# A change to a kernel

A Trainium2 kernel in raw Bass. Each change is traced through the code before it is run; then its result is given, and at the end why.

## The inputs

From the reference program:

~~~python
kernel_name = 'mk_flamingo_gated_d4_seqx_r8_44be9b'
~~~

The reference program's inputs, by name, type and shape:

~~~text
x: float32 [16, 64, 128]
ctx_1024: float32 [16, 64, 128]
mask_SxS2_bk0: bool [64, 64]
g_xattn: float32 [4]
g_ffn: float32 [4]
L0_xattn_igate_w: float32 [8, 384]
L0_xattn_igate_b: float32 [8]
L0_xattn_fgate_w: float32 [8, 384]
L0_xattn_fgate_b: float32 [8]
L0_xattn_ln_scale: float32 [128]
L0_ffn_gate_w1: float32 [128, 128]
L0_ffn_gate_b1: float32 [128]
L0_ffn_gate_w2: float32 [8, 128]
L0_ffn_gate_b2: float32 [8]
L0_ffn_W1: float32 [512, 128]
L0_ffn_b1: float32 [512]
L0_ffn_W2: float32 [128, 512]
L0_ffn_b2: float32 [128]
L0_ffn_TW1: float32 [8, 512, 128]
L0_ffn_Tb1: float32 [8, 512]
L0_ffn_TW2: float32 [8, 128, 512]
L0_ffn_Tb2: float32 [8, 128]
L1_xattn_w_q: float32 [128, 128]
L1_xattn_w_k: float32 [128, 128]
L1_xattn_w_v: float32 [128, 128]
L1_xattn_w_o: float32 [128, 128]
L1_xattn_b_o: float32 [128]
L1_ffn_Wg: float32 [128, 8]
L1_ffn_bg: float32 [8]
L1_ffn_W1: float32 [8, 128, 128]
L1_ffn_b1: float32 [8, 128]
L1_ffn_W2: float32 [8, 128, 128]
L1_ffn_b2: float32 [8, 128]
L2_xattn_Wq: float32 [128, 1024]
L2_xattn_Wkv: float32 [128, 2048]
L2_xattn_Wout: float32 [1024, 128]
L2_xattn_bout: float32 [128]
L2_ffn_W_in: float32 [128, 512]
L2_ffn_b_in: float32 [512]
L2_ffn_W_out: float32 [512, 128]
L2_ffn_b_out: float32 [128]
L3_xattn_Wq: float32 [128, 16, 8]
L3_xattn_Wk: float32 [128, 4, 8]
L3_xattn_Wv: float32 [128, 4, 8]
L3_xattn_Wo: float32 [32, 128]
L3_ffn_U1: float32 [128, 32]
L3_ffn_V1: float32 [32, 512]
L3_ffn_b1: float32 [512]
L3_ffn_U2: float32 [512, 32]
L3_ffn_V2: float32 [32, 128]
L3_ffn_b2: float32 [128]
~~~

## The kernel

This version passes the check below. Parts that the changes do not touch are left out, as marked.

~~~python
import concourse.bass as bass
from concourse import mybir
from contextlib import ExitStack
from collections import namedtuple
P = 128
B, S, D = 16, 64, 128
N = B * S
NT = N // P
TB = P // S
NG = NT // 2
GB = 2 * TB
GN = 2 * P
LN_EPS = 1e-5
CONST = {}
_at = 0
for _name, _w in (("ident", 128), ("eye64", 64), ("cumsum", 128), ("sameb", 128), ("causal", 64),
                  ("head0", 8), ("head1", 16), ("head3", 4), ("pair0", 128), ("pair1", 128), ("parity", 2), ("rank", 8)):
# ... lines 18 to 96 stand in the diff
    kind, *i = step
    two = [(kind, *i, 0), (kind, *i, 1)]
    return {
        "lnA": [], "lnB": [("ln", *i)], "gates": [("gates", *i)], "cs": [("cs", *i)],
        "sc0": [("arow", *i)], "s0": [("s0", *i)], "c0": [("ct0", *i)], "o0": [("o0", *i)],
        "gate": [("h0", *i)], "gmix": [("gb0", *i), ("gtok", *i), ("mb1", *i)],
        "up0": [("up0", *i)], "dn0": two,
        "kv1": [("k1", *i), ("v1", *i)], "q1": [("q1", *i)],
        "sc1": two, "pt1": two, "o1": [("o1", *i)], "ot1": [("ot1", *i)], "y1": [("y1", *i)],
        "lg": [("lg", *i)], "oh": [("oh", *i), ("yb", *i)], "h1": [("h1", *i)], "y1f": two,
        "qkv2": [(w, *i, j) for w in ("q2", "k2", "v2") for j in range(2)],
        "sc2": two, "pt2": two, "o2": two, "y2": [("y2", *i)],
        "wq": [("wt",)], "amax": [("amT", *i), ("amB", *i)], "h2": [("h2", *i)], "y2f": [("y2f", *i)],
        "kv3": [("k3", *i), ("v3", *i)], "q3": [("q3", *i)], "sc3": [("sc3", *i)], "pt3": [("pt3", *i)],
        "o3": [("o3", *i)], "ot3": [("ot3", *i)], "y3": [("y3", *i)],
        "p3": [("p3", *i)], "h3": [("h3", *i)], "qq3": [("qq3", *i)], "y3f": [("y3f", *i)],
    }[kind]
SLOT = {use: n for n, use in enumerate(u for s in SCHEDULE for u in psum_groups(s))}
LAST_USES = {0: lambda g: [], 1: lambda g: [("dn0", g, 2, 0), ("dn0", g, 2, 1)], 2: lambda g: [("y1", g)],
             3: lambda g: [("y1f", g, 1, 0), ("y1f", g, 1, 1)], 4: lambda g: [("y2", 2 * g), ("y2", 2 * g + 1)],
             5: lambda g: [("y2f", g)], 6: lambda g: [("y3", g)], 7: lambda g: [("y3f", g)]}
WITH_BIAS = {2: 0, 4: 1, 5: 2, 7: 3}
def nth(kind, *i):
    here = PLACE[(kind, *i)]
    return sum(1 for s in SCHEDULE[:here + 1] if s[0] == kind)
# ... lines 122 to 124 left out
SOFTMAX = ring("sc1", "sc2", "sc3")
XB_ORDER = [(s[1], s[2]) for s in SCHEDULE if s[0] == "lnB" and s[1] in WITH_BIAS]
LN_ORDER = [(s[1], s[2]) for s in SCHEDULE if s[0] == "lnB"]
SUBLAYER = {"y1": 2, "y2": 4, "y2f": 5, "y3f": 7}
def program(nc, T, out):
# ... lines 130 to 134 left out
    N_AUX = 2
    ctx = ExitStack()
    with ctx:
# ... lines 138 to 141 left out
        x = sb("x", NT, D)
# ... lines 143 to 152 left out
        aux = sb("aux", N_AUX, 8 * S)
# ... lines 154 to 161 left out
        stats = sb("stats", NT, 6)
        mv = sb("mv", NT, 2)
        rstd = sb("rstd", NT)
# ... lines 165 to 172 left out
        gates = sb("gates", NT, 16)
        lf = sb("lf", NT, 8)
        lf2 = sb("lf2", NT, 8)
        cs = sb("cs", NT, 8)
        a_in = sb("a_in", NT, 8)
        adiag = sb("adiag", 2, 8, S)
        dmax = sb("dmax", NT, 8)
        expm = sb("expm", NT, 8)
# ... lines 181 to 193 left out
        g9 = sb("g9", NG, GB)
        g9tok = sb("g9tok", 2, GN)
        g_tok = sb("g_tok", NT, 8)
        mb1 = sb("mb1", NG, 4, GB)
# ... lines 198 to 210 left out
        onehot = sb("onehot", NT, 8)
        oh_gated = sb("oh_gated", NT, 8)
# ... lines 213 to 230 left out
        hid2 = wide[:, :, :, :].rearrange("p r e n -> p (r e n)").rearrange("p (g c n) -> p g c n", g=NG, c=4)
        v3x = v1x[:, :, :, :].rearrange("p r h c -> p (r h) c")[:, 0:NG * GB * 2, :].rearrange("p (g h) c -> p g h c", g=NG)
# ... lines 233 to 253 left out
        Events = namedtuple("Events", (
# ... lines 255 to 258 left out
            "absf_ready", "logsig_ready", "logf_ready", "adiag_ready", "kx0_ready", "kx_ready", "v0x_ready",
            "decay_shifted", "decay_exp", "expm_in", "expm_done", "h0_var", "h0_rstd",
            "hmean_ready", "g9_ready", "xg_ready", "hid0_ready", "shifted", "exp_done",
            "probs_ready", "onehot_ready", "hid_q_ready", "xq_ready", "am_col_ready", "am_one_ready", "w_ready", "wqs_ready",
        ))
        ev = Events(*[sem(n) for n in Events._fields])
# ... lines 265 to 268 left out
        def evacuated(eng, *use):
            eng.wait_ge(bank_free[SLOT[use] % 8], SLOT[use] // 8 + 1)
        def free(*use):
            return bank_free[SLOT[use] % 8]
        def x_updated(eng, L, g):
            if L == 0:
                eng.wait_ge(ev.x_with_l0, nth("o0", g))
# ... lines 276 to 292 left out
        def _(sp):
# ... lines 294 to 326 left out
            for i, name in enumerate(("L1_xattn_b_o", "L2_xattn_bout", "L2_ffn_b_out", "L3_ffn_b2")):
                load(bias_g[:, i, :], T[name].partition_broadcast(P), ev.load_bias)
            for i, w in enumerate(("L1_wqT", "L1_wkT", "L1_wvT", "L1_woT")):
# ... lines 330 to 339 left out
            written(sp, "dn0", NG - 1, 2, 1)
# ... lines 341 to 354 left out
            for g in range(NG):
                x_updated(sp, 7, g)
                sp.dma_start(out[cols(g), :].rearrange("(t p) d -> p t d", p=P), x[:, 2 * g:2 * g + 2, :]).then_inc(ev.stored, 16)
            sp.wait_ge(ev.stored, 16 * NG)
        @block.gpsimd
        def _(pool):
            G.memset(half_neg[:, :], -0.5).then_inc(ev.pool_step, 1)
            pool.wait_ge(ev.pool_step, 1)
            def lnA(L, g):
                a = 2 * g
                pool.wait_ge(ev.ln_stats, nth("lnA", L, g))
                G.tensor_tensor(rstd[:, a:a + 2], mv[:, a:a + 2, 1], half_neg[:, :], ALU.pow).then_inc(ev.rstd_ready, 1)
            def lnB(L, g):
                if L in WITH_BIAS:
                    a = 2 * g
                    pool.wait_ge(ev.bias_ready, 1)
                    pool.wait_ge(ev.xn_ready, nth("lnB", L, g))
                    G.tensor_tensor(x[:, a:a + 2, :], x[:, a:a + 2, :], bias_g[:, WITH_BIAS[L], :].unsqueeze(1).to_broadcast([P, 2, D]),
                                    ALU.add).then_inc(ev.xb_ready, 1)
            def sc0(t):
                evacuated(pool, "cs", t // 2)
                if t >= 2:
                    written(pool, "arow", t - 2)
                G.tensor_tensor(adiag[:, t % 2, :, :], a_in[:, t, :].unsqueeze(2).to_broadcast([P, 8, S]),
                                const("eye64").unsqueeze(1).to_broadcast([P, 8, S]), ALU.mult).then_inc(ev.adiag_ready, 1)
# ... lines 380 to 382 left out
                ring_wait(pool, KX, N_KX, KX_USE, ("sc0", t))
                for b in range(TB):
                    c0 = (TB * t + b) * S
                    last = G.tensor_tensor(kx[:, kx_slot(("sc0", t)), b, 0:8, :], ctxT[:, c0:c0 + S].unsqueeze(1).to_broadcast([P, 8, S]),
                                           const("head0").unsqueeze(2).to_broadcast([P, 8, S]), ALU.mult)
                last.then_inc(ev.kx0_ready, 1)
                if t >= 4:
                    written(pool, "o0", (t - 4) // 2)
# ... lines 391 to 393 left out
                last.then_inc(ev.v0x_ready, 1)
            def o0(g):
                pool.wait_ge(ev.h0_var, g + 1)
                G.tensor_tensor(mrs[:, :], mstat[:, :, 1], half_neg[:, :], ALU.pow).then_inc(ev.h0_rstd, 1)
            parts = {"lnA": lnA, "lnB": lnB, "sc0": sc0, "o0": o0}
# ... lines 399 to 403 left out
        def _(act):
            n_step = [0]
            def step(ins):
                n_step[0] += 1
                ins.then_inc(ev.act_step, 1)
                act.wait_ge(ev.act_step, n_step[0])
            def copy_out(dst, use, src, scale=1.0):
                A.activation(dst, src, ACT.Copy, scale=scale).then_inc(free(*use), 1)
            def lnB(L, g):
                written(act, "ln", L, g)
                copy_out(xnT[:, cols(g)], ("ln", L, g), bank("ln", L, g)[:, 0:GN])
            def gates_(g):
                a = 2 * g
                act.wait_ge(ev.absf_ready, g + 1)
                step(A.activation(lf2[:, a:a + 2, :], lf[:, a:a + 2, :], ACT.Exp, scale=-1.0))
                A.activation(lf[:, a:a + 2, :], lf2[:, a:a + 2, :], ACT.Ln, bias=1.0).then_inc(ev.logsig_ready, 1)
            def sc0(t):
                act.wait_ge(ev.decay_shifted, t + 1)
                A.activation(aux[:, t % N_AUX, :], aux[:, t % N_AUX, :], ACT.Exp).then_inc(ev.decay_exp, 1)
                if t % 2:
                    act.wait_ge(ev.expm_in, t // 2 + 1)
                    A.activation(expm[:, t - 1:t + 1, :], expm[:, t - 1:t + 1, :], ACT.Exp, scale=-1.0).then_inc(ev.expm_done, 1)
            def c0(t):
                written(act, "ct0", t)
                ring_wait(act, PROBS_T, N_PROBS_T, PROBS_T_USE, ("c0", t))
                copy_out(probsT[:, probsT_slot(("c0", t)), 0:512], ("ct0", t), bank("ct0", t)[:, :])
            def gate(g):
                written(act, "h0", g)
                A.activation(hr[:, g % 2, :], bank("h0", g)[:, 0:GN], ACT.Relu, bias=gb1[:, :]).then_inc(free("h0", g), 1)
            def up0(g, c):
                evacuated(act, "up0", g, c)
                h = hid0[:, 2 * c:2 * c + 2, :]
                A.activation(h, h, ACT.Gelu_apprx_tanh).then_inc(ev.hid0_ready, 1)
            def kv1(g):
                written(act, "k1", g)
                copy_out(kT[:, cols(g)], ("k1", g), bank("k1", g)[:, 0:GN])
            def q1(g):
                written(act, "q1", g)
                copy_out(qT[:, cols(g)], ("q1", g), bank("q1", g)[:, 0:GN], scale=8.0 ** -0.5)
            def softmax_exp(kind, t, width):
                if kind == "sc3":
                    act.wait_ge(ev.shifted, nth("sc3", t))
# ... lines 446 to 450 left out
            def pt(kind, i, uses):
                for j, use in enumerate(uses):
# ... lines 453 to 461 left out
            def h1(g, i):
                written(act, "h1", g, i)
                if g >= 1:
                    written(act, "y1f", g - 1, 1, 1)
                for j in range(2):
                    e = 2 * i + j
                    last = A.activation(hid1[:, e, :], bank("h1", g, i)[:, j * GN:(j + 1) * GN], ACT.Gelu, bias=l1_b1[:, e:e + 1])
                last.then_inc(free("h1", g, i), 1)
            def qkv(t):
                if t == 0:
                    act.wait_ge(ev.v0x_ready, NT)
                else:
                    written(act, "sc2", t - 1, 1)
                for w, name in enumerate(("q2", "k2", "v2")):
                    for j in range(2):
                        written(act, name, t, j)
                        if w == 2 and t >= 2:
                            written(act, "o2", t - 2, 1)
                        copy_out((v2[:, t % 2, :] if w == 2 else qk2[:, w, :])[:, 512 * j:512 * j + 512], (name, t, j), bank(name, t, j)[:, :],
                                 scale=0.125 if w == 0 else 1.0)
            def o2(t):
                for j in range(2):
                    written(act, "o2", t, j)
                    if j == 0 and t >= 1:
                        written(act, "y2", t - 1)
                    copy_out(oT2[:, 4 * j:4 * j + 4, :], ("o2", t, j), bank("o2", t, j)[:, :].rearrange("p (c n) -> p c n", c=4))
            def hidden(kind, g, c, func, bias):
# ... lines 489 to 492 left out
                last.then_inc(free(*use), 1)
# ... lines 494 to 496 left out
            parts = {
                "lnB": lnB, "gates": gates_, "sc0": sc0, "c0": c0, "gate": gate, "up0": up0,
                "kv1": kv1, "q1": q1, "sc1": lambda t: softmax_exp("sc1", t, 1024),
                "pt1": lambda t: pt("pt1", t, [("pt1", t, 0), ("pt1", t, 1)]),
                "ot1": lambda g: ot("ot1", g, P, "y1"),
                "h1": h1, "qkv2": qkv, "sc2": lambda t: softmax_exp("sc2", t, 1024),
                "pt2": lambda t: pt("pt2", t, [("pt2", t, 0), ("pt2", t, 1)]),
                "o2": o2, "h2": lambda g, c: hidden("h2", g, c, ACT.Gelu, l2_bin),
                "kv3": lambda g: rows32(kT[0:32, cols(g)], ("k3", g)),
                "q3": lambda g: rows32(qT[0:32, cols(g)], ("q3", g), scale=8.0 ** -0.5),
                "sc3": lambda t: softmax_exp("sc3", t, 256),
                "pt3": lambda g: pt("pt3", g, [("pt3", g)]),
                "ot3": lambda g: ot("ot3", g, 32, "y3"),
                "p3": lambda g: rows32(kT[0:32, cols(g)], ("p3", g)),
                "h3": lambda g, c: hidden("h3", g, c, ACT.Gelu_apprx_tanh, l3_b1),
                "qq3": lambda g: rows32(qT[0:32, cols(g)], ("qq3", g)),
# ... lines 513 to 515 left out
            seen = set()
            loads = {"gate": (ev.load_l0f, 176), "h1": (ev.load_l1f, 96), "h2": (ev.load_l2f, 48), "h3": (ev.load_l3f, 80)}
# ... lines 518 to 524 left out
        def _(v):
# ... lines 526 to 536 left out
            def lnA(L, g):
# ... lines 538 to 542 left out
                s0 = mark(V.bn_stats(stats[:, a, :], x[:, a, :]))
                s1 = mark(V.bn_stats(stats[:, a + 1, :], x[:, a + 1, :]))
                need(s0)
# ... lines 546 to 549 left out
            def lnB(L, g):
                v.wait_ge(ev.rstd_ready, nth("lnA", L, g))
# ... lines 552 to 557 left out
                if L == 5:
                    v.wait_ge(ev.xn_ready, nth("lnB", L, g))
                    mark(V.tensor_reduce(am_part[:, 0, g:g + 1], xn[:, k % 2, :, :].rearrange("p t d -> p (t d)"), AX, ALU.max,
                                         apply_absolute_value=True))
            def gates_(g):
# ... lines 563 to 565 left out
                written(v, "gates", g)
                gp = bank("gates", g)[:, 0:32].rearrange("p (t g) -> p t g", t=2)
                V.tensor_tensor(gates[:, a:a + 2, :], gp, bcast(gate_b[:, :].unsqueeze(1), 2, 16), ALU.add).then_inc(free("gates", g), 1)
                evacuated(v, "gates", g)
                f = gates[:, a:a + 2, 8:16]
                V.scalar_tensor_tensor(lf[:, a:a + 2, :], f, -1.0, f, ALU.mult, ALU.max).then_inc(ev.absf_ready, 1)
            def cs_(g):
                a = 2 * g
                f = gates[:, a:a + 2, 8:16]
                v.wait_ge(ev.logsig_ready, g + 1)
                V.scalar_tensor_tensor(lf2[:, a:a + 2, :], f, 0.0, lf[:, a:a + 2, :], ALU.min, ALU.subtract).then_inc(ev.logf_ready, 1)
                written(v, "cs", g)
                cp = bank("cs", g)[:, 0:16].rearrange("p (t g) -> p t g", t=2)
                mark(V.tensor_copy(cs[:, a:a + 2, :], cp))
                V.tensor_tensor(a_in[:, a:a + 2, :], gates[:, a:a + 2, 0:8], cp, ALU.subtract).then_inc(free("cs", g), 1)
            def sc0(t):
# ... lines 582 to 587 stand in the diff
                V.tensor_tensor(L, L, bcast(dmax[:, t, :].unsqueeze(2), 8, S), ALU.subtract).then_inc(ev.decay_shifted, 1)
                if t % 2:
                    V.tensor_tensor(expm[:, t - 1:t + 1, :], dmax[:, t - 1:t + 1, :], cs[:, t - 1:t + 1, :], ALU.add).then_inc(ev.expm_in, 1)
            def s0(t):
                v.wait_ge(ev.decay_exp, t + 1)
                written(v, "s0", t)
                ring_wait(v, PROBS, N_PROBS, PROBS_USE, ("s0", t))
                V.tensor_tensor(probs[:, probs_slot(("s0", t)), 0:512], bank("s0", t)[:, :], aux[:, t % N_AUX, :], ALU.mult).then_inc(free("s0", t), 1)
            def o0(g):
                a = 2 * g
                v.wait_ge(ev.expm_done, g + 1)
                written(v, "o0", g)
                o = bank("o0", g)[:, 0:272].rearrange("p (h c) -> p h c", c=34)
                n0, n1 = norm0[:, 0, :], norm0[:, 1, :]
                step(V.tensor_copy(n0.rearrange("p (h c) -> p h c", c=2), o[:, :, 32:34]))
                step(V.scalar_tensor_tensor(n1, n0, -1.0, n0, ALU.mult, ALU.max))
                step(V.tensor_tensor(n0, n1, expm[:, a:a + 2, :].rearrange("p t h -> p (t h)"), ALU.max))
                step(V.tensor_scalar(n1, n0, 1e-6, None, ALU.add))
                step(V.reciprocal(n0, n1))
                V.tensor_tensor(hb[:, :].rearrange("p (h a c) -> p h a c", a=2, c=16), o[:, :, 0:32].rearrange("p h (a c) -> p h a c", a=2),
                                bcast(n0.rearrange("p (h a) -> p h a", a=2).unsqueeze(3), 8, 2, 16), ALU.mult).then_inc(free("o0", g), 1)
                evacuated(v, "o0", g)
                h2 = hb[:, :].rearrange("p (t d) -> p t d", t=2)
                s0 = mark(V.bn_stats(mst6[:, 0, :], h2[:, 0, :]))
                s1 = mark(V.bn_stats(mst6[:, 1, :], h2[:, 1, :]))
                need(s0)
# ... lines 614 to 623 left out
            def gate(g):
# ... lines 625 to 628 left out
            def gmix(g):
# ... lines 630 to 634 left out
                V.tensor_scalar(g9[0:8, g, :], o[0:8, 32:32 + GB], 1.0 / S, gb2c[0:8, :], ALU.mult, ALU.add).then_inc(free("gb0", g), 1)
                evacuated(v, "gb0", g)
                if g >= 2:
                    written(v, "dn0", g - 2, 2, 1)
                V.tensor_copy(g9tok[0:9, g % 2, :].rearrange("p (b s) -> p b s", s=S), g9[0:9, g, :].unsqueeze(2).to_broadcast([9, GB, S])).then_inc(ev.g9_ready, 1)
                if g >= 1:
                    written(v, "up0", g - 1, 1)
# ... lines 642 to 645 left out
                V.tensor_scalar(g_tok[:, a:a + 2, :], bank("gtok", g)[:, 0:16].rearrange("p (t e) -> p t e", t=2), tg[:, 4:5], None, ALU.mult).then_inc(free("gtok", g), 1)
                written(v, "mb1", g)
                V.tensor_copy(mb1[:, g, :, :], bank("mb1", g)[:, 0:16].rearrange("p (c b) -> p c b", c=4)).then_inc(free("mb1", g), 1)
                evacuated(v, "mb1", g)
            def up0(g, c):
                written(v, "up0", g, c)
                if g >= 1:
                    written(v, "dn0", g - 1, 2, 1)
                V.tensor_tensor(hid0[:, 2 * c:2 * c + 2, :].rearrange("p c (b s) -> p (c b) s", s=S), bank("up0", g, c)[:, :].rearrange("p (b s) -> p b s", s=S),
                                bcast(mb1[:, g, 2 * c:2 * c + 2, :].rearrange("p c b -> p (c b)").unsqueeze(2), 8, S), ALU.add).then_inc(free("up0", g, c), 1)
            def mix(kind, g, j, scale_of, count):
                before = {}
                for i in range(count):
                    for h in range(2):
# ... lines 660 to 670 left out
                        else:
                            ins.then_inc(free(kind, g, j, h), 1)
            def dn0(g, j):
                evacuated(v, "gtok", g)
                mix("dn0", g, j, lambda t, e: g_tok[:, t, e:e + 1] if e < 8 else tg[:, 4:5], 3)
            def expand_keys(kind, t, heads, rows, mask):
                ring_wait(v, KX, N_KX, KX_USE, (kind, t))
                for b in range(TB):
                    c0 = (TB * t + b) * S
                    last = V.tensor_tensor(kx[0:rows, kx_slot((kind, t)), b, 0:heads, :], kT[0:rows, c0:c0 + S].unsqueeze(1).to_broadcast([rows, heads, S]),
                                           const(mask, rows).unsqueeze(2).to_broadcast([rows, heads, S]), ALU.mult)
                last.then_inc(ev.kx_ready, 1)
            def shift(kind, t, order):
                ring_wait(v, PROBS, N_PROBS, PROBS_USE, (kind, t))
                seen = []
                for j in range(2):
                    written(v, kind, t, j)
                    seen.append(mark(V.tensor_reduce(rmax[:, j, 0:8], bank(kind, t, j)[:, :].rearrange("p (h k) -> p h k", k=S), AX, ALU.max)))
                for j in range(2):
                    need(seen[j])
                    V.tensor_tensor(order(j), bank(kind, t, j)[:, :].rearrange("p (h k) -> p h k", k=S), bcast(rmax[:, j, 0:8].unsqueeze(2), 8, S),
                                    ALU.subtract).then_inc(free(kind, t, j), 1)
            def values(kind, use, g, dst, pairs):
                w = 16 * pairs
                written(v, *use)
                V.tensor_tensor(dst[:, :, 0:16].rearrange("p (b h) c -> p b h c", b=GB),
                                bank(*use)[:, 0:GB * w].rearrange("p (b h c) -> p b h c", b=GB, c=16),
                                bcast(const("pair1")[:, 0:w].rearrange("p (h c) -> p h c", c=16).unsqueeze(1), GB, pairs, 16), ALU.mult).then_inc(free(*use), 1)
            def normalise(L, g, pairs, reader):
# ... lines 700 to 705 left out
                V.tensor_tensor(att[:, g % 2, 0:32 * pairs].rearrange("p (h a c) -> p h a c", a=2, c=8),
                                o[:, :, 0:16].rearrange("p h (a c) -> p h a c", a=2), bcast(r.unsqueeze(3), 2 * pairs, 2, 8), ALU.mult).then_inc(free(f"o{L}", g), 1)
            def add_out(use, ts, col):
                written(v, *use)
                V.scalar_tensor_tensor(x[:, ts, :], bank(*use)[:, 0:(ts.stop - ts.start) * D].rearrange("p (t d) -> p t d", d=D), col, x[:, ts, :],
                                       ALU.mult, ALU.add).then_inc(free(*use), 1)
# ... lines 712 to 715 left out
            def sc1(t):
                evacuated(v, "k1", t // 2)
                expand_keys("sc1", t, 16, P, "head1")
                shift("sc1", t, lambda j: probs[:, probs_slot(("sc1", t)), 512 * j:512 * j + 512].rearrange("p (h k) -> p h k", k=S))
            def kv1(g):
                if g >= 2:
                    written(v, "o1", g - 2)
                values("kv1", ("v1", g), g, v1x[:, g % 2, :, :], 8)
            def lg(g):
# ... lines 725 to 727 left out
                written(v, "lg", g)
                l_, m_, r_ = route[:, 0, :, :], route[:, 1, :, :], route[:, 2, :, :]
                V.tensor_tensor(l_, bank("lg", g)[:, 0:16].rearrange("p (t e) -> p t e", t=2), bcast(l1_bg[:, :].unsqueeze(1), 2, 8), ALU.add).then_inc(free("lg", g), 1)
                evacuated(v, "lg", g)
# ... lines 732 to 738 left out
            def oh(g):
                written(v, "oh", g)
                V.tensor_copy(ohT[0:8, g % 2, :], bank("oh", g)[0:8, 0:GN]).then_inc(free("oh", g), 1)
                add_out(("yb", g), slice(2 * g, 2 * g + 2), tg[:, 5:6])
                evacuated(v, "yb", g)
            def y1f(g, j):
                mix("y1f", g, j, lambda t, e: oh_gated[:, t, e:e + 1], 4)
            def sc2(t):
                pr = probs[:, probs_slot(("sc2", t)), :].rearrange("p (h a k) -> p h a k", a=2, k=S)
                shift("sc2", t, lambda j: pr[:, :, j, :])
            def pt2(t):
                v.wait_ge(ev.exp_done, SOFTMAX.index(("sc2", t)) + 1)
                pp = probs[:, probs_slot(("sc2", t)), :].rearrange("p (h k) -> p h k", k=S)
                step(V.tensor_reduce(rsum[:, 0, :], pp, AX, ALU.add))
                step(V.reciprocal(rsum[:, 1, :], rsum[:, 0, :]))
                V.tensor_tensor(pp, pp, bcast(rsum[:, 1, :].unsqueeze(2), 16, S), ALU.mult).then_inc(ev.probs_ready, 1)
            def y2(t):
                g = t // 2
                v.wait_ge(ev.xb_ready, XB_ORDER.index((4, g)) + 1)
                add_out(("y2", t), slice(t, t + 1), tg[:, 2:3])
            def wq():
                v.wait_ge(ev.load_l2f, 48)
                written(v, "up0", NG - 1, 1)
                for w, (src, dst) in enumerate(((l2_win, l2_wq), (l2_wout, l2_wout))):
# ... lines 763 to 773 left out
                V.tensor_copy(l2_winT, bank("wt")[:, :]).then_inc(free("wt"), 1)
# ... lines 775 to 778 left out
            def amax(k):
                n = NG if k == 0 else 2 * NG
# ... lines 781 to 783 left out
                V.tensor_copy(am_row[0:1, :], bank("amT", k)[0:1, 0:P]).then_inc(free("amT", k), 1)
# ... lines 785 to 787 left out
                V.tensor_scalar(am_b[:, k, 0:1], bank("amB", k)[:, 0:1], 1e-8, None, ALU.max).then_inc(free("amB", k), 1)
# ... lines 789 to 792 left out
                if k == 0:
                    for g in range(NG):
                        evacuated(v, "ln", 5, g)
                    round16([xnT[:, cols(g)] for g in range(NG)], k, ev.xq_ready)
            def round16(pieces, k, done):
                n = [mark(V.tensor_scalar(q, q, am_b[:, k, 1:2], ROUND, ALU.mult, ALU.add)) for q in pieces]
                m = []
                for q, c in zip(pieces, n):
                    need(c)
                    m.append(mark(V.tensor_scalar(q, q, ROUND, 32767.0, ALU.subtract, ALU.min)))
# ... lines 803 to 809 left out
            def y2f(g):
                round16([hid2[:, g, 2 * j:2 * j + 2, :] for j in range(2)], 1, ev.hid_q_ready)
                finish(("y2f", g), g, tg[:, 6:7])
            def sc3(t):
                evacuated(v, "k3", t // 2)
                expand_keys("sc3", t, 4, 32, "head3")
                ring_wait(v, PROBS, N_PROBS, PROBS_USE, ("sc3", t))
                written(v, "sc3", t)
                pr = probs[:, probs_slot(("sc3", t)), 0:256].rearrange("p (h k) -> p h k", k=S)
                V.tensor_tensor(pr, bank("sc3", t)[:, 0:256].rearrange("p (h k) -> p h k", k=S), bcast(mask3[:, :].unsqueeze(1), 4, S), ALU.add).then_inc(free("sc3", t), 1)
                evacuated(v, "sc3", t)
# ... lines 821 to 824 left out
            parts = {
                "lnA": lnA, "lnB": lnB, "gates": gates_, "cs": cs_, "sc0": sc0, "s0": s0, "o0": o0,
                "gate": gate, "gmix": gmix, "up0": up0, "dn0": dn0,
                "kv1": kv1, "sc1": sc1, "o1": lambda g: normalise(1, g, 8, "ot1"),
                "y1": lambda g: finish(("y1", g), g, tg[:, 1:2]),
                "lg": lg, "oh": oh, "y1f": y1f, "sc2": sc2, "pt2": pt2, "y2": y2,
                "wq": wq, "amax": amax, "h2": h2, "y2f": y2f,
                "kv3": lambda g: values("kv3", ("v3", g), g, v3x[:, g, :, :], 2),
                "sc3": sc3, "o3": lambda g: normalise(3, g, 2, "ot3"),
                "y3": lambda g: finish(("y3", g), g, tg[:, 3:4]),
                "y3f": lambda g: finish(("y3f", g), g, tg[:, 7:8]),
# ... lines 836 to 848 left out
            for s in SCHEDULE:
                kind, *i = s
                if s == ("o0", 0):
                    constants()
                if s == ("lnA", 2, 0):
# ... lines 854 to 860 left out
        def _(pe):
# ... lines 862 to 877 left out
            def transposes(use, sources, rows=P):
                o = open_(*use)
                for c, src in enumerate(sources):
                    last = PE.transpose(o[0:rows, c * P:(c + 1) * P], src, ident)
                done(last)
            def lnB(L, g):
                pe.wait_ge(ev.xn_ready, nth("lnB", L, g))
                k = LN_ORDER.index((L, g))
                transposes(("ln", L, g), [xn[:, k % 2, 0, :], xn[:, k % 2, 1, :]])
            def gates_(g):
                evacuated(pe, "ln", 0, g)
                if g == 0:
                    pe.wait_ge(ev.load_ctx, 16)
                    pe.wait_ge(ev.load_gate, 48)
                o = open_("gates", g)
                for h in range(2):
                    t, gg = 2 * g + h, o[:, h * 16:(h + 1) * 16]
                    mm(gg, tok(xnT, t), gate_w[:, 0, :], stop=False)
                    mm(gg, tok(ctxT, t), gate_w[:, 1, :], start=False, stop=False)
                    last = mm(gg, tok(ctxT, t), gate_w[:, 2, :], start=False)
                done(last)
            def cs_(g):
                o = open_("cs", g)
                pe.wait_ge(ev.logf_ready, g + 1)
                done(mm(o[:, 0:16], const("cumsum"), lf2[:, 2 * g:2 * g + 2, :].rearrange("p t h -> p (t h)")))
            def sc0(t):
                o = open_("arow", t)
                pe.wait_ge(ev.adiag_ready, t + 1)
                done(mm(o[:, :], const("sameb"), adiag[:, t % 2, :, :].rearrange("p h k -> p (h k)")))
            def s0(t):
                o = open_("s0", t)
                pe.wait_ge(ev.kx0_ready, t + 1)
                for b in range(TB):
                    last = mm(o[b * S:(b + 1) * S, :], batch(xnT, t, b), kx[:, kx_slot(("sc0", t)), b, 0:8, :].rearrange("p h k -> p (h k)"))
                done(last)
            def c0(t):
                evacuated(pe, "s0", t)
                p = probs[:, probs_slot(("s0", t)), :]
                transposes(("ct0", t), [p[:, c * P:(c + 1) * P] for c in range(4)])
            def o0(g):
                o = open_("o0", g)
                if g == 0:
                    pe.wait_ge(ev.consts_set, 1)
                for h in range(2):
                    t = 2 * g + h
                    evacuated(pe, "ct0", t)
                    pe.wait_ge(ev.v0x_ready, t + 1)
                    pT = probsT[:, probsT_slot(("c0", t)), :]
                    for b in range(TB):
                        for i in range(4):
                            last = mm(o[b * S:(b + 1) * S, (4 * h + i) * 34:(4 * h + i + 1) * 34], pT[:, i * P + b * S:i * P + (b + 1) * S], v0x[:, t % 4, b, i, :])
                done(last)
            def gate(g):
                if g == 0:
                    pe.wait_ge(ev.load_l0f, 176)
                evacuated(pe, "ln", 1, g)
                o = open_("h0", g)
                done(mm(o[:, 0:GN], gw1[:, :], xnT[:, cols(g)]))
            def gmix(g):
                o = open_("gb0", g)
                pe.wait_ge(ev.hmean_ready, g + 1)
                hm = hmean[:, g * GB:(g + 1) * GB]
                for e in range(8):
# ... lines 941 to 951 left out
            def up0(g, c):
                o = open_("up0", g, c)
# ... lines 954 to 961 left out
            def dn0(g, j):
                pe.wait_ge(ev.hid0_ready, nth("up0", g, 1))
                if g == 0:
                    pe.wait_ge(ev.load_l0d, 80)
                for h in range(2):
                    o = open_("dn0", g, j, h)
# ... lines 968 to 976 left out
                    for a in range(2):
                        last = mm(o[a * S:(a + 1) * S, b * width:(b + 1) * width], batch(ctxT, 2 * g, b), w)
                done(last)
            def kv1(g):
                if g == 0:
                    pe.wait_ge(ev.load_l1, 64)
                o = open_("k1", g)
                done(mm(o[:, 0:GN], l1_w[:, 1, :], ctxT[:, cols(g)]))
                values(("v1", g), g, l1_w[:, 2, :], 128)
            def q1(g):
                evacuated(pe, "ln", 2, g)
                o = open_("q1", g)
                done(mm(o[:, 0:GN], l1_w[:, 0, :], xnT[:, cols(g)]))
            def sc1(t):
                evacuated(pe, "q1", t // 2)
                pe.wait_ge(ev.kx_ready, t + 1)
                for j in range(2):
                    o = open_("sc1", t, j)
                    for b in range(TB):
                        last = mm(o[b * S:(b + 1) * S, :], batch(qT, t, b), kx[:, kx_slot(("sc1", t)), b, 8 * j:8 * j + 8, :].rearrange("p h k -> p (h k)"))
                    done(last)
            def pt1(t):
                pe.wait_ge(ev.exp_done, SOFTMAX.index(("sc1", t)) + 1)
                p = probs[:, probs_slot(("sc1", t)), :]
                for j in range(2):
                    transposes(("pt1", t, j), [p[:, c * P:(c + 1) * P] for c in range(4 * j, 4 * j + 4)])
            def weighted(L, g, pairs, source, vx):
                o = open_(f"o{L}", g)
                for h in range(2):
                    pT = source(h)
                    for b in range(TB):
                        for i in range(pairs):
                            c0 = (h * pairs + i) * 18
                            last = mm(o[b * S:(b + 1) * S, c0:c0 + 18], pT[:, i * P + b * S:i * P + (b + 1) * S], vx[:, (TB * h + b) * pairs + i, :])
                done(last)
            def o1(g):
                evacuated(pe, "v1", g)
                for t in (2 * g, 2 * g + 1):
                    for j in range(2):
                        evacuated(pe, "pt1", t, j)
                weighted(1, g, 8, lambda h: probsT[:, probsT_slot(("pt1", 2 * g + h)), :], v1x[:, g % 2, :, :])
# ... lines 1018 to 1026 left out
            def lg(g):
# ... lines 1028 to 1030 left out
                o = open_("lg", g)
# ... lines 1032 to 1034 left out
            def h1(g, i):
                o = open_("h1", g, i)
# ... lines 1037 to 1039 left out
            def oh(g):
                pe.wait_ge(ev.onehot_ready, g + 1)
                transposes(("oh", g), [onehot[:, 2 * g, :], onehot[:, 2 * g + 1, :]], rows=8)
                evacuated(pe, "oh", g)
# ... lines 1044 to 1047 left out
            def y1f(g, j):
                for i in (2 * j, 2 * j + 1):
                    evacuated(pe, "h1", g, i)
                for h in range(2):
                    o = open_("y1f", g, j, h)
# ... lines 1053 to 1068 left out
                    for a in range(2):
                        last = mm(o[a * S:(a + 1) * S, :].rearrange("p (h d) -> p h d", d=S), batch(ctxT, t, b), v_w[:, :, a, :])
                    done(last)
            def sc2(t):
                q, k = qk2[:, 0, :], qk2[:, 1, :]
                for w in ("q2", "k2"):
                    for j in range(2):
                        evacuated(pe, w, t, j)
                for a in range(2):
                    o = open_("sc2", t, a)
                    for b in range(TB):
                        for h in range(8):
                            at = h * P + b * S
                            last = mm(o[b * S:(b + 1) * S, h * S:(h + 1) * S], q[a * S:(a + 1) * S, at:at + S], k[a * S:(a + 1) * S, at:at + S])
                    done(last)
            def pt2(t):
                pe.wait_ge(ev.probs_ready, t + 1)
                p = probs[:, probs_slot(("sc2", t)), :]
                for j in range(2):
                    transposes(("pt2", t, j), [p[:, c * P:(c + 1) * P] for c in range(4 * j, 4 * j + 4)])
            def o2(t):
                for b in range(TB):
                    evacuated(pe, "v2", t, b)
                pT, vv = probsT[:, probsT_slot(("pt2", t)), :], v2[:, t % 2, :]
                for j in range(2):
                    evacuated(pe, "pt2", t, j)
                    o = open_("o2", t, j)
                    for h in range(4):
                        hp = 4 * j + h
                        for b in range(TB):
                            for a in range(2):
                                last = mm(o[a * S:(a + 1) * S, h * P + b * S:h * P + (b + 1) * S],
                                          vv[a * S:(a + 1) * S, b * 512 + hp * S:b * 512 + (hp + 1) * S],
                                          pT[a * S:(a + 1) * S, hp * P + b * S:hp * P + (b + 1) * S])
                    done(last)
            def y2(t):
                for j in range(2):
                    evacuated(pe, "o2", t, j)
                o = open_("y2", t)
# ... lines 1108 to 1128 left out
            def y2f(g):
# ... lines 1130 to 1132 left out
                o = open_("y2f", g)
# ... lines 1134 to 1136 left out
                done(last)
            def kv3(g):
                if g == 0:
                    pe.wait_ge(ev.load_l3, 96)
                o = open_("k3", g)
                done(mm(o[0:32, 0:GN], l3_wkv[:, 0, :], ctxT[:, cols(g)]))
                values(("v3", g), g, l3_wkv[:, 1, :], 32)
            def q3(g):
                if g == 0:
                    pe.wait_ge(ev.wqs_ready, 1)
                evacuated(pe, "ln", 6, g)
                o = open_("q3", g)
                done(mm(o[0:32, 0:GN], l3_wqs[:, :], xnT[:, cols(g)]))
            def sc3(t):
                evacuated(pe, "q3", t // 2)
                o = open_("sc3", t)
                pe.wait_ge(ev.kx_ready, NT + t + 1)
                for b in range(TB):
                    last = mm(o[b * S:(b + 1) * S, 0:256], batch(qT[0:32, :], t, b), kx[0:32, kx_slot(("sc3", t)), b, 0:4, :].rearrange("p h k -> p (h k)"))
                done(last)
            def pt3(g):
                pe.wait_ge(ev.exp_done, SOFTMAX.index(("sc3", 2 * g + 1)) + 1)
                transposes(("pt3", g), [probs[:, probs_slot(("sc3", 2 * g + h)), c * P:(c + 1) * P] for h in range(2) for c in range(2)])
            def o3(g):
                evacuated(pe, "v3", g)
                evacuated(pe, "pt3", g)
                pT = probsT[:, probsT_slot(("pt3", g)), :]
                weighted(3, g, 2, lambda h: pT[:, h * GN:(h + 1) * GN], v3x[:, g, :, :])
            def p3(g):
                if g == 0:
                    pe.wait_ge(ev.load_l3f, 80)
                evacuated(pe, "ln", 7, g)
                o = open_("p3", g)
                done(mm(o[0:32, 0:GN], l3_u1[:, :], xnT[:, cols(g)]))
            def h3(g, c):
                evacuated(pe, "p3", g)
                o = open_("h3", g, c)
# ... lines 1174 to 1176 left out
            def qq3(g):
                o = open_("qq3", g)
                for c in range(4):
                    if c % 2 == 0:
                        evacuated(pe, "h3", g, c // 2)
                    last = mm(o[0:32, 0:GN], l3_u2[:, c, :], hid2[:, g, c, :], start=(c == 0), stop=(c == 3))
                done(last)
            def y3f(g):
                evacuated(pe, "qq3", g)
                o = open_("y3f", g)
# ... lines 1187 to 1189 left out
            parts = {
                "lnB": lnB, "gates": gates_, "cs": cs_, "sc0": sc0, "s0": s0, "c0": c0, "o0": o0,
                "gate": gate, "gmix": gmix, "up0": up0, "dn0": dn0,
                "kv1": kv1, "q1": q1, "sc1": sc1, "pt1": pt1, "o1": o1, "ot1": lambda g: ot(1, g, P),
                "y1": lambda g: out_project(1, g, l1_w[:, 3, :], P),
                "lg": lg, "h1": h1, "oh": oh, "y1f": y1f,
                "qkv2": qkv, "sc2": sc2, "pt2": pt2, "o2": o2, "y2": y2,
                "wq": wq, "amax": amax, "h2": h2, "y2f": y2f,
                "kv3": kv3, "q3": q3, "sc3": sc3, "pt3": pt3, "o3": o3, "ot3": lambda g: ot(3, g, 32),
                "y3": lambda g: out_project(3, g, l3_wo[0:32, :], 32),
                "p3": p3, "h3": h3, "qq3": qq3, "y3f": y3f,
# ... lines 1201 to 1264 left out
~~~

## The check

Each version is built for the chip and then run in the instruction-level simulator with its race detector on. The run must end, and the outputs must be finite and agree with the reference within bounds. A version can fail by a data race, a semaphore race, a deadlock, NaN or inf, wrong values, a read of memory that it has not written, or a refusal by the build. The simulator fills memory that was never written with NaN and refuses most reads of bytes that still belong to an earlier tile. The race detector takes semaphore waits and drains, with what follows from them, as order. Queue order serves between TensorE's matmuls and transposes, except in the row-tile case below; on another engine it does not order a compute instruction's write after an earlier compute instruction's read, whatever the distance. It also counts as data races, when nothing orders them, two engines on one PSUM bank and 32-partition quadrant, reads included; two matmuls from different row tiles of one tiling mode into one bank and quadrant; and two Pool instructions in which different Q7 cores both read or both write the same 16 partitions, the cores being counted from each operand's start partition. A wait on an engine's compute instruction covers its earlier compute instructions. Most reads of SBUF or PSUM bytes last written under another tensor's name are refused, padding included.

## Change 1, to the kernel above

~~~diff
--- before.py
+++ after.py
@@ -18,79 +18,102 @@
     CONST[_name] = (_at, _w)
     _at += _w
 NCONST = _at
-SKEW_1, SKEW_2 = 37.0, 12.0
 N_KX, N_PROBS, N_PROBS_T = 2, 3, 3
 KX_USE = {"sc0": lambda t: ("s0", t), "sc1": lambda t: ("sc1", t), "sc3": lambda t: ("sc3", t)}
 PROBS_USE = {"s0": lambda t: ("c0", t), "sc1": lambda t: ("pt1", t), "sc2": lambda t: ("pt2", t), "sc3": lambda t: ("pt3", t // 2)}
 PROBS_T_USE = {"c0": lambda t: ("o0", t // 2), "pt1": lambda t: ("o1", t // 2), "pt2": lambda t: ("o2", t), "pt3": lambda g: ("o3", g)}
 RINGS = ((KX_USE, N_KX), (PROBS_USE, N_PROBS), (PROBS_T_USE, N_PROBS_T))
 REUSE = {
-    "gmix": lambda g: ("up0", g - 1, 1), "up0": lambda g, c: ("dn0", g - 1, 2), "h1": lambda g, i: ("y1f", g - 1, 1),
-    "qkv2": lambda t: ("sc2", t - 1) if t else ("sc0", NT - 1), "sc2": lambda t: ("o2", t - 2), "o2": lambda t: ("y2", t - 1),
+    "gmix": lambda g: [("up0", g - 1, 1)], "up0": lambda g, c: [("dn0", g - 1, 2)], "h1": lambda g, i: [("y1f", g - 1, 1)],
+    "qkv2": lambda t: [("sc2", t - 1), ("o2", t - 2), ("sc0", NT - 1)], "o2": lambda t: [("y2", t - 1)],
+    "sc0": lambda t: [("s0", t - 2), ("o0", (t - 4) // 2)], "kv1": lambda g: [("o1", g - 2)],
+    "o1": lambda g: [("ot1", g - 2)], "ot1": lambda g: [("y1", g - 2)], "o3": lambda g: [("ot3", g - 2)], "ot3": lambda g: [("y3", g - 2)],
 }
-def interleave(chains, skew):
-    due = [g * skew for g in range(len(chains))]
-    at = [0] * len(chains)
-    names = {s for chain in chains for _, s in chain}
-    out, now = [], 0.0
-    while any(at[g] < len(chain) for g, chain in enumerate(chains)):
-        placed = set(out)
-        for g in sorted(range(len(chains)), key=lambda g: due[g]):
-            if at[g] == len(chains[g]):
+COST = {
+    "lnA": (0.8, 0, 0, 0.9), "lnB": (0.55, 0.12, 0, 0.65), "gates": (0, 0.6, 0.3, 2.5), "cs": (0, 0.03, 0.2, 0.2),
+    "sc0": (0, 0.85, 2.0, 0.55), "s0": (0, 1.75, 0.65, 0.05), "c0": (0, 0.25, 0, 0.65), "o0": (0, 1.7, 4.4, 0.1),
+    "gate": (0, 0.45, 0.7, 0.1), "gmix": (0, 0.6, 2.9, 0.1), "up0": (0, 7.8, 0.7, 1.0), "dn0": (0, 5.3, 1.3, 0.1),
+    "kv1": (0, 1.3, 0.65, 0), "q1": (0, 0.43, 0, 0.5), "sc1": (2.3, 3.5, 2.5, 1.1), "pt1": (0, 0.43, 0, 1.1),
+    "o1": (0, 2.0, 0.7, 0.1), "ot1": (0, 0.11, 0, 0.5), "y1": (0, 0.43, 0.4, 0.1),
+    "lg": (0, 0.15, 1.2, 0.1), "h1": (0, 0.87, 0, 0.8), "oh": (0, 0.6, 0.9, 0.1), "y1f": (0, 3.5, 2.2, 0.1),
+    "qkv2": (0, 6.9, 0, 1.1), "sc2": (0, 3.5, 2.5, 1.1), "pt2": (2.6, 0.43, 0, 1.1), "o2": (0, 3.5, 0, 0.6), "y2": (0, 1.75, 0.3, 0.1),
+    "y2f": (1.6, 1.75, 0.4, 0.1), "q3": (0, 0.43, 0, 0.5), "sc3": (0.7, 0.8, 1.3, 0.5), "pt3": (0, 0.11, 0, 0.6),
+    "o3": (0, 0.9, 0.4, 0.1), "ot3": (0, 0.11, 0, 0.5), "y3": (0, 0.43, 0.4, 0.1), "p3": (0, 0.43, 0, 0.5),
+    "h3": (0, 1.75, 0, 0.8), "qq3": (0, 1.75, 0, 0.5), "y3f": (0, 0.43, 0.4, 0.1),
+}
+LEAD = 0.5
+def interleave(chains):
+    ready, at = [0.0] * len(chains), [0] * len(chains)
+    names = {s for chain in chains for s in chain}
+    out, pe_free, dve_free = [], 0.0, 0.0
+    while len(out) < len(names):
+        placed, best = set(out), None
+        for g, chain in enumerate(chains):
+            if at[g] == len(chain):
                 continue
-            cost, step = chains[g][at[g]]
-            held = REUSE[step[0]](*step[1:]) if step[0] in REUSE else None
-            free = held not in names or held in placed
+            step = chain[at[g]]
+            pre, pe, post, rest = COST[step[0]]
+            free = step[0] not in REUSE or all(s in placed for s in REUSE[step[0]](*step[1:]) if s in names)
             for use, depth in RINGS:
                 users = [s for s in out if s[0] in use]
                 if step[0] in use and len(users) >= depth:
                     kind, i = users[-depth]
                     free = free and use[kind](i) in placed
-            if free:
-                now = max(now, due[g])
-                out.append(step)
-                due[g], at[g] = now + cost, at[g] + 1
-                break
-        else:
-            raise ValueError("no step can be placed")
+            if not free:
+                continue
+            start = max(ready[g], dve_free) + pre if pre else ready[g]
+            start = max(start, pe_free) if pe else start
+            if best is None or start + LEAD < best[0]:
+                best = (start, g, step)
+        start, g, step = best
+        pre, pe, post, rest = COST[step[0]]
+        if pre:
+            dve_free = start
+        if pe:
+            pe_free = start + pe
+        if post:
+            dve_free = max(dve_free, start + pe) + post
+        ready[g] = (dve_free if post else start + pe) + rest
+        out.append(step)
+        at[g] += 1
     return out
 def schedule():
     def first(g):
         a, b = 2 * g, 2 * g + 1
         return [
-            (3.0, ("lnA", 0, g)), (2.0, ("lnB", 0, g)),
-            (4.0, ("gates", g)), (3.0, ("cs", g)),
-            (3.0, ("sc0", a)), (3.0, ("sc0", b)), (1.0, ("s0", a)), (1.0, ("s0", b)), (3.0, ("c0", a)), (2.0, ("c0", b)), (5.0, ("o0", g)),
-            (2.0, ("lnA", 1, g)), (2.0, ("lnB", 1, g)),
-            (3.0, ("gate", g)), (3.0, ("gmix", g)),
-            (9.0, ("up0", g, 0)), (9.0, ("up0", g, 1)),
-            (5.0, ("dn0", g, 0)), (5.0, ("dn0", g, 1)), (6.0, ("dn0", g, 2)),
-            (1.0, ("kv1", g)),
-            (2.0, ("lnA", 2, g)), (2.0, ("lnB", 2, g)), (2.0, ("q1", g)),
-            (4.0, ("sc1", a)), (4.0, ("sc1", b)), (4.0, ("pt1", a)), (3.0, ("pt1", b)),
-            (3.0, ("o1", g)), (2.0, ("ot1", g)), (3.0, ("y1", g)),
-            (2.0, ("lnA", 3, g)), (2.0, ("lnB", 3, g)),
-            (2.0, ("lg", g)), (1.0, ("h1", g, 0)), (1.0, ("h1", g, 1)), (2.0, ("oh", g)), (1.0, ("h1", g, 2)), (2.0, ("h1", g, 3)),
-            (3.0, ("y1f", g, 0)), (4.0, ("y1f", g, 1)),
-            (2.0, ("lnA", 4, g)), (2.0, ("lnB", 4, g)),
-            (6.0, ("qkv2", a)), (5.0, ("sc2", a)), (6.0, ("qkv2", b)), (5.0, ("sc2", b)),
-            (5.0, ("pt2", a)), (4.0, ("o2", a)), (4.0, ("pt2", b)), (3.0, ("y2", a)), (4.0, ("o2", b)), (3.0, ("y2", b)),
-            (2.0, ("lnA", 5, g)), (2.0, ("lnB", 5, g)),
+            ("lnA", 0, g), ("lnB", 0, g),
+            ("gates", g), ("cs", g),
+            ("sc0", a), ("sc0", b), ("s0", a), ("s0", b), ("c0", a), ("c0", b), ("o0", g),
+            ("lnA", 1, g), ("lnB", 1, g),
+            ("gate", g), ("gmix", g),
+            ("up0", g, 0), ("up0", g, 1),
+            ("dn0", g, 0), ("dn0", g, 1), ("dn0", g, 2),
+            ("kv1", g),
+            ("lnA", 2, g), ("lnB", 2, g), ("q1", g),
+            ("sc1", a), ("sc1", b), ("pt1", a), ("pt1", b),
+            ("o1", g), ("ot1", g), ("y1", g),
+            ("lnA", 3, g), ("lnB", 3, g),
+            ("lg", g), ("h1", g, 0), ("h1", g, 1), ("oh", g), ("h1", g, 2), ("h1", g, 3),
+            ("y1f", g, 0), ("y1f", g, 1),
+            ("lnA", 4, g), ("lnB", 4, g),
+            ("qkv2", a), ("sc2", a), ("qkv2", b), ("sc2", b),
+            ("pt2", a), ("o2", a), ("pt2", b), ("y2", a), ("o2", b), ("y2", b),
+            ("lnA", 5, g), ("lnB", 5, g),
         ]
     def second(g):
         a, b = 2 * g, 2 * g + 1
         return [
-            (4.0, ("y2f", g)),
-            (2.0, ("lnA", 6, g)), (2.0, ("lnB", 6, g)), (2.0, ("q3", g)),
-            (2.0, ("sc3", a)), (2.0, ("sc3", b)), (3.0, ("pt3", g)),
-            (2.0, ("o3", g)), (2.0, ("ot3", g)), (2.0, ("y3", g)),
-            (2.0, ("lnA", 7, g)), (2.0, ("lnB", 7, g)), (2.0, ("p3", g)), (3.0, ("h3", g, 0)), (3.0, ("h3", g, 1)),
-            (2.0, ("qq3", g)), (2.0, ("y3f", g)),
+            ("y2f", g),
+            ("lnA", 6, g), ("lnB", 6, g), ("q3", g),
+            ("sc3", a), ("sc3", b), ("pt3", g),
+            ("o3", g), ("ot3", g), ("y3", g),
+            ("lnA", 7, g), ("lnB", 7, g), ("p3", g), ("h3", g, 0), ("h3", g, 1),
+            ("qq3", g), ("y3f", g),
         ]
     middle = [("amax", 0)] + [("h2", g, c) for g in range(NG) for c in range(2)] + [("kv3", g) for g in range(NG)] + [("amax", 1)]
-    one = interleave([first(g) for g in range(NG)], SKEW_1)
+    one = interleave([first(g) for g in range(NG)])
     one.insert(one.index(("y1f", NG - 1, 0)), ("wq",))
-    return one + middle + interleave([second(g) for g in range(NG)], SKEW_2)
+    return one + middle + interleave([second(g) for g in range(NG)])
 SCHEDULE = schedule()
 PLACE = {s: n for n, s in enumerate(SCHEDULE)}
 def psum_groups(step):
@@ -582,6 +605,8 @@
                 written(v, "arow", t)
                 ar = bank("arow", t)[:, :].rearrange("p (h k) -> p h k", h=8)
                 L = aux[:, t % N_AUX, :].rearrange("p (h k) -> p h k", h=8)
+                if t >= N_AUX:
+                    evacuated(v, "s0", t - N_AUX)
                 V.tensor_tensor(L, ar, bcast(const("causal").unsqueeze(1), 8, S), ALU.add).then_inc(free("arow", t), 1)
                 evacuated(v, "arow", t)
                 step(V.tensor_reduce(dmax[:, t, :], L, AX, ALU.max))
~~~

### Trace

1. The hunks, in order.
 - `SKEW_1, SKEW_2` are removed. `REUSE` now returns lists, and gains entries for `sc0`, `kv1`, `o1`, `ot1`, `o3` and `ot3`. `qkv2` takes over the `o2(t-2)` condition from `sc2`.
 - `COST` and `LEAD` are added. `interleave` becomes a list scheduler over modelled PE and DVE time.
 - `first` and `second` lose their numeric costs, and the calls lose the skews. The result alters `SCHEDULE`, `PLACE`, `SLOT` (bank `SLOT % 8`), the ring slots and `nth` counts.
 - DVE `sc0` gains `if t >= N_AUX: evacuated(v, "s0", t - N_AUX)` before the write of `aux[:, t % 2]`.

2. Names. B=16, S=64 give N=1024, NT=8, NG=4, TB=2. Every kind in `first` and `second` has a `COST` row, `y2f` and `qq3` included. `wq`, `amax`, `h2` and `kv3` are placed outside `interleave`. No printed line still uses `SKEW_1`. `while len(out) < len(names)` ends when all steps are placed, since each step is distinct.

3. Does a later group overtake an earlier one at the same position? Many waits assume ascending order: `absf_ready, g + 1`, `adiag_ready, t + 1`, `kx_ready, t + 1`, `hmean_ready, g + 1`. `pe_free` and `dve_free` never fall, and every step has `pe` or `pre`. If position s-1 kept its order, `ready[g] <= ready[g+1]`. The test `start + LEAD < best[0]` scans g upwards, so the higher group loses unless the lower one is blocked. A `REUSE` condition of g+1 names a same or later step than that of g, and ring conditions are common to both. Same positions therefore stay in group order.

4. Two positions of one kind are a separate question: can `sc0(2)` precede `sc0(1)`? `sc0(2)` needs `("s0", 0)`, which follows `sc0(1)` in chain 0. `sc0(3)` needs `s0(1)`, and `sc0(6)` needs `s0(4)` and `o0(1)`. The order 0..7 holds, and so do the counts `kx0_ready` and `v0x_ready`. `pt2(2)` follows `qkv2(3)`, which needs `o2(1)` and so `pt2(1)`; `probs_ready, t + 1` holds.

5. Can `sc1(2)` precede `sc1(1)`? That would hang, since PE would wait for `kx_ready` 3 with only 2 given. No `REUSE` entry forbids it. Chain 1 cannot place `up0(1,0)` before `dn0(0,2)`. It then needs 2×7.8 + 3×5.3 = 31.5 of PE time, plus `kv1`, `lnA`, `lnB` and `q1`. Chain 0 needs about 18 from there to `sc1(1)` and wins ties. Even one long PE step of chain 1 before each PE step of chain 0 leaves chain 1 in `dn0` then. The same gate separates later groups.

6. Can `sc3(2)` precede `sc3(1)`? The second part has no such gate, so it is run by hand.
 - `y2f(0)` starts 1.6, `dve_free` 3.75. `lnA(6,0)` 4.65, `lnB(6,0)` 6.1, `q3(0)` 6.87, ready 7.8.
 - `sc3(0)` would start 8.5; `y2f(1)` at 7.7 wins, since 8.2 < 8.5. `dve_free` 9.85.
 - `sc3(0)` starts 10.55, `dve_free` 12.65, ready 13.15.
 - `sc3(1)` would start 13.85; `lnA(6,1)` 13.45 + 0.5 = 13.95 is not less. `sc3(1)` is placed.
 - Chain 0 runs on through `y3`. `sc3(2)` comes at 32.93 and `sc3(3)` at 36.23, with `y2f(2)` at 36.63. `sc3(4)` comes at 60.56 and `sc3(5)` at 63.86, against `lnA(6,3)` 63.46, which lacks the lead.
 The order is 0,1,2,...,7, which `kx_ready, NT + t + 1` needs.

7. Forward waits: an engine waiting for a step placed later could hang.
 - ACT `qkv`: `written(act, "sc2", t - 1, 1)` and `written(act, "o2", t - 2, 1)` match the list. At t=0 `v0x_ready, NT` is covered by `("sc0", NT - 1)`.
 - ACT `o2`: `y2(t-1)` is listed. ACT `h1`: `y1f(g-1,1)` is listed.
 - Pool `sc0`: `arow(t-2)` is earlier and `o0((t-4)//2)` is listed; t=2 gives -1, which is not in `names`.
 - DVE `kv1`: `o1(g-2)` is listed. DVE `gmix` waits for `up0(g-1,1)`, listed, and `dn0(g-2,2)`, implied through `up0(g-1)`. DVE `up0`: `dn0(g-1,2)` is listed.
 The guards of `normalise` and `ot` are left out; the new entries for `o1`, `ot1`, `o3` and `ot3` fit buffers of two.

8. The `aux` reuse. With closer placement `sc0(2)` may follow `s0(0)` at once. The DVE adds into `aux[:, 0]` that `s0(0)` read. Queue order on DVE does not order that write after the read. `evacuated(v, "s0", 0)` waits for the increment on that very reading instruction, and `s0(0)` is placed earlier by `REUSE`, so it cannot hang. At t=7 it waits for `s0(5)`. The ACT `Exp` on that slot was waited for by `decay_exp, t + 1` in `s0`.

9. Is `hr[:, g % 2]` at risk, since `gate` has no `REUSE` entry and `gmix(1)` is held by `up0(0,1)`? ACT writes slot 1 again in `gate(3)`. The DVE reader lines are left out. If the read stands in DVE `gate(1)`, `lnB(1,3)` on DVE comes after it: chain 3 needs `sc0(6)`, held by `o0(1)`, then four more DVE-heavy steps, while `gate(1)` is a few microseconds behind `o0(1)`. `xn_ready`, the PE transposes and `ln(1,3)` carry that to ACT. This closes on the printed part.

10. Can the scheduler run out of placeable steps? `best` would be None and the unpacking would fail. PROBS has depth 3, and `sc2(0)` is read by `pt2(0)`, which follows `sc2(1)`. Two foreign users between them, such as `sc1(4)` and `sc1(5)`, would block `sc2(1)` for ever. Summed latency from `dn0(0,2)` to `sc2(0)` is about 75 before contention. Chain 1 reaches `sc1` near 55, so `sc1(2)` and `sc1(3)` come earlier. Chain 2 has to pass its own 31.5 of `up0` and `dn0` after `dn0(1,2)`, contended by two preferred chains. Chain 0 is preferred on ties, which favours `sc2(1)` first, but the margin is not proved by these sums. For `pt1(0)`, `pt1(1)` the gap is one short step, and two `c0` steps between them would need a group still in its first phase.

11. PSUM. `SLOT` follows the new order, and every compute engine walks the same `SCHEDULE`. `evacuated` and `free` use the same `SLOT`, so bank counts stay consistent. The `LN_ORDER`, `XB_ORDER` and `SOFTMAX` indices are derived from it too.
 The inserted `wq` waits for `up0(3,1)`, which is before `y1f(3,0)` in chain 3.

12. Weighing. No race or forward wait was found. What remains open is a blocked ring in the modelled schedule (step 10) and guards in left-out lines. The riskiest new access is the closer rewrite of `aux`, closed by `evacuated(v, "s0", t - N_AUX)`. The forecast is that the version passes.

Verdict before the run: it passes the check (chance of passing: 73 in 100).

### Result

The version deadlocked.

~~~text
DeadlockException: Deadlock detected!
simulate(): machine quiescent with 14 timeline(s) still parked — deadlock:
  Core 0: DVE waits for PE, PE waits for DVE.
  Core 0: DVE is stuck at I-1621 (TensorReduce, kernel.py:713): psum_written (Sem100) is 102 and must be >= 103. PE I-3434 (Matmult, kernel.py:896) would add 1, but comes 2 instructions after I-3432, where PE is stuck; 290 more instructions would add to it.
  Core 0: PE is stuck at I-3432 (EventSemaphore, just before kernel.py:896): kx_ready (Sem142) is 2 and must be >= 3. DVE I-1631 (TensorTensor, kernel.py:705)
~~~

## Trying a fix

Step 5 names this hang and wrongly rules it out. PE waits in `sc1(2)` for `kx_ready` 3; DVE gave 2 and waits for `psum_written` 103, before I-1631 (message cut). `sc1` and `sc3` must count by placement.

~~~diff
--- before.py
+++ after.py
@@ -1015,5 +1015,5 @@
             def sc1(t):
                 evacuated(pe, "q1", t // 2)
-                pe.wait_ge(ev.kx_ready, t + 1)
+                pe.wait_ge(ev.kx_ready, nth("sc1", t))
                 for j in range(2):
                     o = open_("sc1", t, j)
@@ -1176,5 +1176,5 @@
                 evacuated(pe, "q3", t // 2)
                 o = open_("sc3", t)
-                pe.wait_ge(ev.kx_ready, NT + t + 1)
+                pe.wait_ge(ev.kx_ready, NT + nth("sc3", t))
                 for b in range(TB):
                     last = mm(o[b * S:(b + 1) * S, 0:256], batch(qT[0:32, :], t, b), kx[0:32, kx_slot(("sc3", t)), b, 0:4, :].rearrange("p h k -> p (h k)"))
~~~

The second `sc1` now waits for 2, which DVE has given, so `psum_written` can advance. All eight `sc1` steps precede `sc3`, so `NT` plus the place among `sc3` steps is exact. `SCHEDULE`, slots and banks stay as built. The `kx` and `probs` rings already go by placement. What remains is a fault beyond the hang, such as a reuse of `rmax` or a left-out guard that assumes ascending tiles; a pass is likelier than not. Chance of passing: 70 in 100.

The patched version passed the check.

The run confirms that counting `sc1` by placement cures the deadlock; the patched version was not run on a chip. `SCHEDULE` is unchanged, so no overlap is given up. "`sc1` and `sc3` must count by placement" says too much for `sc3`: in step 6's order both thresholds are equal, and no run tested that edit alone. `probs_ready, t + 1` still rests on the `REUSE` order of step 4. That the `kx` and `probs` rings go by placement rests on left-out lines, since `ring`, `ring_wait`, `kx_slot` and `probs_slot` are not printed.

## Why change 1 failed

A wait counted by tile index needs its producer in tile order, and no `REUSE` entry orders `sc1`. Just after `sc1(0)`, `COST` starts `sc1(1)` at `dve_free` + 2.3 + 1.1, a ready `sc1(2)` at `dve_free` + 2.3, ahead by more than `LEAD`. Before, `SKEW_1` of 37.0 spaced the chains.

A chip would hang too: the Trainium skill's "Debugging Trainium Hangs" lists unsatisfiable semaphore waits as a cause.

The trace in hindsight. Step 5 asked the right question. Its 31.5 and "about 18" add up, but it assumed that chain 1 gets at most "one long PE step" before each PE step of chain 0. The `pre` term breaks that.

After a `dn0` of chain 1 its next step starts at `dve_free` + 0.1, while `sc1(0)` starts at `dve_free` + 2.3, so chain 1 wins repeatedly.

Worked for chains 0 and 1 alone (not run), counting from the end of PE work in `up0(1,0)`: `dn0(1,2)`, `kv1(1)`, `lnA(2,1)`, `lnB(2,1)` and `q1(1)` all precede `sc1(0)`. That step is placed at 38.37. Then `sc1(2)` could start at 46.67 and `sc1(1)` at 47.77, a gap of 1.1 against a `LEAD` of 0.5.

Step 3 argues for two chains at the same position. It does not cover chains at different positions, where a start more than `LEAD` later in the lower chain is enough. Step 5's closing sentence, that the same gate separates later groups, rests on the same broken assumption. The summed latencies in step 10 also neglect this starvation.

The patched version keeps the overtaking and makes the wait follow it.

To carry over. When a change reorders the schedule, check each wait whose threshold is a tile or group index, such as `t + 1` or `g + 1`, against the producer's count in the new order. Where no dependency fixes that order, simulate the selection rule, including terms such as `pre` and `LEAD`, across the tiles of different chains.
